# A change to a kernel

A Trainium2 kernel in raw Bass. Each change is traced through the code before it is run; then its result is given, and at the end why.

## The inputs

From the reference program:

~~~python
kernel_name = 'mk_decoder_preln_d2_seqx_r8_a92c1d'
~~~

The reference program's inputs, by name, type and shape:

~~~text
x: float32 [8, 256, 128]
ctx_2048: float32 [8, 256, 256]
mask_BxS2_fk1: float32 [8, 256]
mask_BxS2_ik0: int32 [8, 256]
L0_attn_Wq: float32 [128, 64]
L0_attn_Wk: float32 [128, 64]
L0_attn_Wv: float32 [128, 128]
L0_attn_Wg: float32 [128, 128]
L0_attn_Wgk1: float32 [128, 16]
L0_attn_Wgk2: float32 [16, 64]
L0_attn_bgk2: float32 [64]
L0_attn_norm_w: float32 [16]
L0_attn_Wo: float32 [128, 128]
L0_xattn_W_src: float32 [256, 256]
L0_xattn_b_src: float32 [256]
L0_xattn_W_tgt: float32 [128, 128]
L0_xattn_b_tgt: float32 [128]
L0_xattn_W_out: float32 [128, 256]
L0_xattn_b_out: float32 [128]
L0_ffn_router_w: float32 [128, 8]
L0_ffn_router_b: float32 [8]
L0_ffn_w1: float32 [8, 128, 1024]
L0_ffn_w2: float32 [8, 512, 128]
L1_attn_W_DQ: float32 [128, 32]
L1_attn_W_UQ: float32 [32, 128]
L1_attn_W_QR: float32 [32, 64]
L1_attn_W_DKV: float32 [128, 32]
L1_attn_W_UK: float32 [32, 128]
L1_attn_W_UV: float32 [32, 128]
L1_attn_W_KR: float32 [128, 4]
L1_attn_W_O: float32 [128, 128]
L1_xattn_b: float32 [1]
L1_ffn_w_gate: float32 [128, 8]
L1_ffn_b_gate: float32 [8]
L1_ffn_W1: float32 [8, 128, 512]
L1_ffn_b1: float32 [8, 512]
L1_ffn_W2: float32 [8, 512, 128]
L1_ffn_b2: float32 [8, 128]
~~~

## The kernel

This version passes the check below. Parts that the changes do not touch are left out, as marked.

~~~python
import numpy as np
import concourse.bass as bass
from concourse import mybir
from contextlib import ExitStack
FP32 = mybir.dt.float32
BF16 = mybir.dt.bfloat16
I32 = mybir.dt.int32
U32 = mybir.dt.uint32
ALU = mybir.AluOpType
ACT = mybir.ActivationFunctionType
AX = mybir.AxisListType
B, T, D, DC = 8, 256, 128, 256
P = 128
TILES = B * T // P
QT = 4
QN = QT * P
QUADS = TILES // QT
QB = QN // T
CHUNK = 64
GH, DK, DV = 8, 8, 16
XH, XD = 8, 16
STRIP = 32
XG = XH // 4
Q_PARTS = (0, 0, 0, None, 1, 1, 2)
K_PARTS = (0, 1, 2, None, 0, 1, 0)
SLOT_ROWS = len(Q_PARTS) * XD
ROW_BIAS = 3 * XD
ROW_MAX = ROW_BIAS + 1
MH, MD, MR, ML = 16, 8, 4, 32
MG = MH // 4
EXP, F = 8, 512
SLOTS = 24
EPS = 1e-5
BIG = 1e30
CLIP = 80.0
X_COLS, M_COLS = D + XH, D + MH
CONST_PLAN = [("ident", 128), ("chunk_mask", 128), ("tri", 128), ("ones", 128), ("head_mask", 8),
# ... lines 38 to 41 left out
WEIGHT_PLAN = [("wq", 128), ("wk", 128), ("wv", 128), ("wg", 128), ("wgk1", 16), ("wgk2", 128), ("bgk", 1),
# ... lines 43 to 47 left out
def columns(plan):
    at, out = 0, {}
    for name, n in plan:
        out[name] = (at, n)
        at += n
    return out, at
CC, CN = columns(CONST_PLAN)
WC, WN = columns(WEIGHT_PLAN)
def build(nc, A):
    ctx = ExitStack()
    with ctx:
        def sb(name, shape, dt=FP32):
            return ctx.enter_context(nc.sbuf_tensor(name, shape, dt))
        sems = {}
        def S(name):
            if name not in sems:
                sems[name] = ctx.enter_context(nc.semaphore(name))
            return sems[name]
        cst = sb("cst", [P, CN])
        wts = sb("wts", [P, WN])
        def C(name, rows=P, r0=0):
            a, n = CC[name]
            return cst[r0:r0 + rows, a:a + n]
        def W(name, rows=P, r0=0):
            a, n = WC[name]
            return wts[r0:r0 + rows, a:a + n]
# ... lines 74 to 95 left out
        oT = sb("oT", [P, QN])
        ctxT = sb("ctxT", [P, 2, QN])
        mask_row = sb("mask_row", [P, B * T])
        mask_bias = sb("mask_bias", [1, B * T], BF16)
# ... lines 100 to 102 left out
        mask_i = mask_row[:, :].bitcast(I32)
        qa = sb("qa", [P, MG, QN])
        ka = sb("ka", [P, MG, QN])
        vm = sb("vm", [P, QT, MH, STRIP])
        vx = vm[:, :, 0:XH, :]
# ... lines 108 to 111 left out
        sel_kp = sb("sel_kp", [P, 3, XH, P], BF16)
        q_parts = sb("q_parts", [P, 3, QN], BF16)
        k_parts = sb("k_parts", [P, 3, QN], BF16)
        qs, ks0 = (t[:, :, :].rearrange("p g t -> p (g t)").bitcast(BF16).rearrange("p (h t) -> p h t", h=XH)
                   for t in (qa, ka))
        neg_max = sb("neg_max", [P, QT, XH])
        nm_rest = sb("nm_rest", [P, QT, XH])
        nm_parts = sb("nm_parts", [P, QT, 3, XH], BF16)
        nm_rows = sb("nm_rows", [3 * XH, QN], BF16)
        lr, absz, negz, cum = (
            pT[0:rows, c // 2, c % 2 * QN:(c % 2 + 1) * QN] for c, rows in enumerate((16, P, P, P)))
        eb, enb, ke, kd = (qa[:, g, :] for g in range(MG))
        lat, tq, xo0, xo1 = (t[:, :, :].rearrange("p a b -> p (a b)") for t in (gate, vg, o_sb, o_sq))
# ... lines 125 to 144 left out
        pos = sb("pos", [P, TILES], U32)
        slot_ge = sb("slot_ge", [P, SLOTS, EXP])
        slot_f = sb("slot_f", [P, SLOTS])
        slot_e = sb("slot_e", [P, SLOTS], I32)
        zeros = sb("zeros", [P, D])
        w1 = sb("w1", [P, EXP * 2 * F])
        w2 = sb("w2", [P, EXP * 4 * D])
        ks1 = w2[:, 4 * QN:8 * QN].bitcast(BF16).rearrange("p (h t) -> p h t", h=XH)
        ks = (ks0, ks1)
        w1b, w2b = w1[:, 0:EXP * F], w1[:, EXP * F:2 * EXP * F]
        hidT = pT[:, 0, :].rearrange("p (s f) -> p s f", s=2)
        xs, xsT, ys = (pT[:, 1, k * 256:(k + 1) * 256].rearrange("p (s d) -> p s d", s=2) for k in range(3))
        act_a = am[:, 0, :, :].rearrange("p h i -> p (h i)").rearrange("p (s f) -> p s f", s=2)
        hid = am[:, 1, :, :].rearrange("p h i -> p (h i)").rearrange("p (s f) -> p s f", s=2)
        ps = ctx.enter_context(nc.psum_tensor("ps", [P, 8, 512], FP32))
        def bank(b, rows=P, r0=0):
            return ps[r0:r0 + rows, b, :]
        ident = C("ident")
        block = ctx.enter_context(nc.Block())
        def tri3(ap, k):
            return ap.rearrange("p (a b) -> p a b", a=k)
        def dve_wait(v, sem, value):
            v.wait_ge(sem, value)
            v.memset(unused[0:1, 0:1], 0.0)
        def dve_ln(v, n):
            for j in range(QT):
                v.bn_stats(stats[:, j, :], xq[:, j, :]).then_inc(S("ln_stats"), 1)
            dve_wait(v, S("ln_stats"), (n + 1) * QT)
            for j in range(QT):
                i = v.bn_aggr(mv[:, j, :], stats[:, j, :])
            i.then_inc(S("ln_mv"), 1)
            v.wait_ge(S("ln_rstd"), n + 1)
            v.wait_ge(S("ln_mv"), n + 1)
            for j in range(QT):
                v.tensor_scalar(xn[:, j, :], xq[:, j, :], mv[:, j, 0:1], rstd[:, j:j + 1],
                                ALU.subtract, ALU.mult).then_inc(S("ln_xn"), 1)
        def pool_ln(g, n):
            g.wait_ge(S("ln_mv"), n + 1)
            g.tensor_tensor(ve[:, :], mv[:, :, 1], C("eps")[:, 0:QT], ALU.add).then_inc(S("ln_ve"), 1)
            g.wait_ge(S("ln_ve"), n + 1)
            g.tensor_tensor(rstd[:, :], ve[:, :], C("neg_half")[:, 0:QT], ALU.pow).then_inc(S("ln_rstd"), 1)
        def pe_ln(pe, n, b):
            for j in range(QT):
                pe.wait_ge(S("ln_xn"), n * QT + j + 1)
                i = pe.transpose(bank(b)[:, j * P:(j + 1) * P], xn[:, j, :], ident)
            i.then_inc(S("ln_xnT_ps"), 1)
        def act_ln(a, n, b):
            a.wait_ge(S("ln_xnT_ps"), n + 1)
            a.activation(xnT[:, :], bank(b), ACT.Copy).then_inc(S("ln_xnT"), 1)
# ... lines 194 to 209 left out
            def scores(j):
                pe.wait_ge(S("qe_bd"), n * QT + j + 1)
                if j == 3:
                    pe.wait_ge(S("kdn"), n + 1)
                pe.matmul(bank(j), ke_bd[:, j, :], qe_bd[:, j % 2, :, :], start=True, stop=True)\
                  .then_inc(S("sc_ps"), 1)
            def outputs(j):
                b, t = j // 2, j % 2
                pe.wait_ge(S("am"), 2 * (n * QT + j + 1))
                if j == 2:
                    pe.wait_ge(S("silu"), n + 1)
                for h in range(GH):
                    i = pe.matmul(bank(5 + b, STRIP, STRIP * (h % 4))[:, h // 4 * T + t * P:h // 4 * T + (t + 1) * P],
                                  vx[:, j, h, :], am[:, j % 2, h, :], start=True, stop=True, skip_group_check=True)
                i.then_inc(S("o_ps"), 1)
# ... lines 225 to 270 left out
        def chunks(ap, odd):
            return ap.rearrange("p (j c t) -> p j c t", c=2, t=CHUNK)[:, :, odd, :]
# ... lines 273 to 308 left out
        def dve_gla(v, n):
# ... lines 310 to 327 left out
            eb3 = eb.rearrange("p (c t) -> p c t", t=CHUNK)
            last = eb3[:, :, CHUNK - 1:CHUNK].broadcast_to([P, QN // CHUNK, CHUNK])
            v.tensor_tensor(kd.rearrange("p (c t) -> p c t", t=CHUNK),
                            ke.rearrange("p (c t) -> p c t", t=CHUNK), last, ALU.mult).then_inc(S("kd"), 1)
            def masked(j):
                v.wait_ge(S("sc_ps"), n * QT + j + 1)
                if j >= 2:
                    v.wait_ge(S("o_ps"), n * QT + j - 1)
                for r in (0, CHUNK):
                    v.tensor_tensor(am[r:r + CHUNK, j % 2, :, r:r + CHUNK],
                                    bank(j, CHUNK, r).rearrange("p (h i) -> p h i", h=GH),
                                    C("chunk_mask", CHUNK, r)[:, r:r + CHUNK].unsqueeze(1)
                                    .broadcast_to([CHUNK, GH, CHUNK]), ALU.mult).then_inc(S("am"), 1)
# ... lines 341 to 380 left out
        def pool_gla(g, n):
            g.wait_ge(S("qe"), n + 1)
            for j in range(QT):
                if j >= 2:
                    g.wait_ge(S("sc_ps"), n * QT + j - 1)
                g.tensor_tensor(qe_bd[:, j % 2, :, :],
                                qe[:, j, :].unsqueeze(1).broadcast_to([P, GH, CHUNK]),
                                C("head_mask").unsqueeze(2).broadcast_to([P, GH, CHUNK]), ALU.mult)\
                 .then_inc(S("qe_bd"), 1)
            g.wait_ge(S("silu"), n + 1)
            g4 = gate[:, :, :].rearrange("p a (h d) -> p (a h) d", d=DV)
            g.tensor_tensor(g4, g4, W("norm_w").unsqueeze(1).broadcast_to([P, QT * GH, DV]), ALU.mult)\
             .then_inc(S("gw"), 1)
            for b in range(QB):
                hs = slice(2 * b * GH, 2 * (b + 1) * GH)
                g.wait_ge(S("ss"), QB * n + b + 1)
                g.tensor_tensor(ss[:, hs], ss[:, hs], C("eps")[:, hs], ALU.add).then_inc(S("ss_e"), 1)
                g.wait_ge(S("ss_e"), QB * n + b + 1)
                g.tensor_tensor(rs[:, hs], ss[:, hs], C("neg_half")[:, hs], ALU.pow).then_inc(S("rs"), 1)
        UB = XH // 2
        UX = QB * UB
        def unit(e):
            return e // UB, 2 * (e % UB)
        ORDER = [("M", 0), ("M", 1), ("M", 2), ("M", 3), ("N", 0), ("M", 4), ("M", 5), ("E", 0), ("M", 6),
                 ("E", 1), ("M", 7), ("E", 2), ("N", 1), ("E", 3), ("E", 4), ("E", 5), ("E", 6), ("E", 7)]
        SCORES = [k for k in ORDER if k[0] != "N"]
        def pair(kind, e):
            return 2 * (SCORES.index((kind, e)) % 3)
        PACK_BANKS = {"k": (2, 4, 6, 7, 2, 4, 6, 7), "q": (6, 7, 4, 5, 6, 7, 6, 7)}
        def pe_project(pe, n):
            pe.wait_ge(S("ctx_in"), 16 * (n + 1))
            for half in range(2):
                i = pe.matmul(bank(3), W("x_k")[:, half * P:(half + 1) * P], ctxT[:, half, :],
                              start=(half == 0), stop=(half == 1))
            i.then_inc(S("xk_ps"), 1)
            for j in range(QT):
                o = bank(5)[:, j * P:(j + 1) * P]
                for half in range(2):
                    pe.matmul(o, ctxT[:, half, j * P:(j + 1) * P], W("x_v")[:, half * P:(half + 1) * P],
                              start=(half == 0), stop=False)
                i = pe.matmul(o, C("ones", 1), W("x_vb", 1), start=False, stop=True)
            i.then_inc(S("xv_ps"), 1)
        def pe_pack(pe, side, n, h):
# ... lines 424 to 429 left out
            if side == "q":
                for part, (lo, rows) in enumerate(((0, 64), (64, 32), (96, 16))):
                    i = pe.matmul(bank(banks[h], rows, lo), sel_qp[:, h, lo:lo + rows], q_parts[:, part, :],
                                  start=True, stop=True)
            else:
                for part in range(3):
                    i = pe.matmul(bank(banks[h]), sel_kp[:, part, h, :], k_parts[:, part, :],
                                  start=(part == 0), stop=(part == 2))
            i.then_inc(S(side + "_slots_ps"), 1)
        def pe_keys(pe, n):
            for h in range(XH):
                pe_pack(pe, "k", n, h)
        def pe_xattn(pe, n, layer):
# ... lines 443 to 446 left out
            def before(k):
                at = SCORES.index(k)
                if at == 0:
                    pe.wait_ge(S("mask_row_in"), 16 * (n + 1))
                if at < UB:
                    pe.wait_ge(S("q_slots"), XH * n + 2 * at + 2)
                if at >= 3:
                    kind, e = SCORES[at - 3]
                    pe.wait_ge(S("mx_read" if kind == "M" else "ex_read"), UX * n + e + 1)
            def max_scores(e):
                b, h0 = unit(e)
                before(("M", e))
                for jj in range(2):
                    for qt in range(2):
                        q0 = b * T + qt * P
                        i = pe.matmul(bank(pair("M", e) + jj)[:, qt * T:(qt + 1) * T],
                                      qs[0:SLOT_ROWS, h0 + jj, q0:q0 + P],
                                      kl[0:SLOT_ROWS, h0 + jj, b * T:(b + 1) * T], start=True, stop=True)
                i.then_inc(S("mx_ps"), 1)
            def exp_scores(e):
                b, h0 = unit(e)
                before(("E", e))
                if e % UB == 0:
                    pe.wait_ge(S("max_in"), 48 * (QB * n + b + 1))
                for jj in range(2):
                    for kt in range(2):
                        k0 = b * T + kt * P
                        i = pe.matmul(bank(pair("E", e) + jj)[:, kt * T:(kt + 1) * T],
                                      kl[0:SLOT_ROWS, h0 + jj, k0:k0 + P],
                                      qs[0:SLOT_ROWS, h0 + jj, b * T:(b + 1) * T], start=True, stop=True)
                i.then_inc(S("ex_ps"), 1)
            def max_rows(b):
                pe.wait_ge(S("nm_parts"), QB * n + b + 1)
                for t in range(2):
                    i = pe.matmul(bank(6 + b, 3 * XH)[:, t * P:(t + 1) * P],
                                  nm_parts[:, 2 * b + t, :, :].rearrange("p l h -> p (l h)"), ident_b[:, :],
                                  start=True, stop=True)
                i.then_inc(S("nm_ps"), 1)
            def values(e):
# ... lines 486 to 489 left out
                if e == 0:
                    pe.wait_ge(S("xva"), n + 1)
                for jj in range(2):
                    g, r = (h0 + jj) // 4, STRIP * ((h0 + jj) % 4)
# ... lines 494 to 499 left out
            def to_tokens(b):
                pe.wait_ge(S("xo"), QB * n + b + 1)
                for t in range(2):
                    for g in range(XG):
                        i = pe.matmul(bank(2 + b)[:, t * X_COLS:(t + 1) * X_COLS],
                                      on[b][:, g * T + t * P:g * T + (t + 1) * P],
                                      C("x_sel")[:, g * X_COLS:(g + 1) * X_COLS], start=(g == 0), stop=(g == XG - 1))
                i.then_inc(S("x_tokens"), 1)
# ... lines 508 to 538 left out
        def act_parts(a, side, n, src, scale, ready, count):
            parts = q_parts if side == "q" else k_parts
            a.wait_ge(S(ready), count)
            a.activation(parts[:, 0, :], src, ACT.Copy, scale=scale).then_inc(S(side + "_part0"), 1)
            a.wait_ge(S(side + "_rest"), n + 1)
            a.activation(parts[:, 1, :], rest[side], ACT.Copy).then_inc(S(side + "_part1"), 1)
        def dve_parts(v, side, n, src, scale):
            parts = q_parts if side == "q" else k_parts
            v.wait_ge(S(side + "_part0"), n + 1)
            v.scalar_tensor_tensor(rest[side], src, scale, parts[:, 0, :], ALU.mult, ALU.subtract)\
             .then_inc(S(side + "_rest"), 1)
            v.wait_ge(S(side + "_rest"), n + 1)
            v.wait_ge(S(side + "_part1"), n + 1)
            v.tensor_tensor(parts[:, 2, :], rest[side], parts[:, 1, :], ALU.subtract)\
             .then_inc(S(side + "_part2"), 1)
        def act_slots(a, side, n, layer):
            out, ones = (qs, "q_one") if side == "q" else (ks[layer], "k_ones")
            for h in range(XH):
                a.wait_ge(S(side + "_slots_ps"), XH * n + h + 1)
                a.activation(out[0:SLOT_ROWS, h, :], bank(PACK_BANKS[side][h], SLOT_ROWS), ACT.Identity,
                             bias=C(ones, SLOT_ROWS)).then_inc(S(side + "_slots"), 1)
        def act_key_part(a, part, n, q, layer):
            if part == 1:
                a.wait_ge(S("k_rest"), n + 1)
                a.activation(k_parts[:, 1, :], rest["k"], ACT.Copy).then_inc(S("k_part1"), 1)
                return
            if layer == 0:
                a.wait_ge(S("kf"), n + 1)
            else:
                a.wait_ge(S("k_in"), 16 * (q + 1))
            a.activation(k_parts[:, 0, :], kf if layer == 0 else ctxT[:, 0, :], ACT.Copy)\
             .then_inc(S("k_part0"), 1)
        def dve_keys(v, n, q):
            v.wait_ge(S("xk_ps"), n + 1)
            v.scalar_tensor_tensor(kf, bank(3), W("x_kb"), mask_row[:, bass.ds(q * QN, QN)], ALU.add, ALU.mult)\
             .then_inc(S("kf"), 1)
        def dve_key_parts(v, n, q):
            dve_parts(v, "k", n, kf, 1.0)
            v.wait_ge(S("xv_ps"), n + 1)
            m = mask_col[:, bass.ds(q * QT, QT)].unsqueeze(2).unsqueeze(3).broadcast_to([P, QT, XH, XD])
            v.tensor_tensor(xv[0][:, :, :, 0:XD], bank(5).rearrange("p (a h d) -> p a h d", a=QT, h=XH), m,
                            ALU.mult).then_inc(S("xva"), 1)
        def pool_key_parts(g, n, q):
            g.wait_ge(S("k_part0"), n + 1)
            g.tensor_tensor(rest["k"], ctxT[:, 0, :], k_parts[:, 0, :], ALU.subtract).then_inc(S("k_rest"), 1)
            g.wait_ge(S("k_rest"), n + 1)
            g.wait_ge(S("k_part1"), n + 1)
            g.tensor_tensor(k_parts[:, 2, :], rest["k"], k_parts[:, 1, :], ALU.subtract)\
             .then_inc(S("k_part2"), 1)
        def act_xattn(a, n, q, layer):
            MX = QB * MH // 2
            act_parts(a, "q", n, qf, float(XD) ** -0.5, "qf", n + 1)
            act_slots(a, "q", n, layer)
            if layer == 1:
                a.wait_ge(S("v_in"), 16 * (q + 1))
                a.wait_ge(S("mpv"), MX * (q + 1))
                a.activation(vx[:, :, :, 0:XD], ctxT[:, 1, :].rearrange("p (a h d) -> p a h d", a=QT, h=XH),
                             ACT.Copy).then_inc(S("xva"), 1)
            def copy_values(b):
                a.wait_ge(S("pv"), UX * n + UB * (b + 1))
                a.activation(on[b], bank(6 + b), ACT.Copy).then_inc(S("xo"), 1)
# ... lines 600 to 622 left out
        def dve_xattn(v, n, q, layer):
            cols = bass.ds(q * QN, QN)
            if layer == 0:
                v.wait_ge(S("xq_ps"), n + 1)
                v.scalar_tensor_tensor(qf, bank(1), W("x_qb"), mask_row[:, cols], ALU.add, ALU.mult)\
                 .then_inc(S("qf"), 1)
            else:
                v.wait_ge(S("ln_xnT"), 3 * n + 2)
                hb = has[:, bass.ds(q * QB, QB)].unsqueeze(2).broadcast_to([P, QB, T])
                v.tensor_tensor(tri3(qf, QB), tri3(xnT[:, :], QB), hb, ALU.mult).then_inc(S("qf"), 1)
            v.wait_ge(S("qf"), n + 1)
            dve_parts(v, "q", n, qf, float(XD) ** -0.5)
            STEPS = 4 + layer
            def minus_max(b):
                step = [layer * 4 * QB * QUADS + STEPS * (QB * q + b)]
                def done(i):
                    step[0] += 1
                    i.then_inc(S("nm_step"), 1)
                    v.wait_ge(S("nm_step"), step[0])
# ... lines 642 to 671 left out
            for b in range(QB):
                xb = xq[:, 2 * b:2 * b + 2, :]
                if layer == 0:
                    v.wait_ge(S("xout_ps"), QB * n + b + 1)
                    v.tensor_tensor(xb, xb, bank(b)[:, 0:T].rearrange("p (a d) -> p a d", a=2), ALU.add)\
                     .then_inc(S("x2"), 1)
                else:
                    v.wait_ge(S("xon"), QB * n + b + 1)
                    v.tensor_tensor(xb, xb, gate[:, 2 * b:2 * b + 2, :], ALU.add).then_inc(S("x2"), 1)
            v.wait_ge(S("x2"), QB * (n + 1))
        def sp_xattn(sp, n, q, layer):
            sp.wait_ge(S("k_slots"), XH * (n + 1))
            sp.dma_start(ks[layer][ROW_BIAS:ROW_BIAS + 1, :, :],
                         mask_bias[:, bass.ds(q * QN, QN)].unsqueeze(1).broadcast_to([1, XH, QN]))\
              .then_inc(S("mask_row_in"), 16)
            for b in range(QB):
                sp.wait_ge(S("nm_rows"), QB * n + b + 1)
                for part in range(3):
                    sp.dma_start(qs[ROW_MAX + part:ROW_MAX + part + 1, :, b * T:(b + 1) * T],
                                 nm_rows[part * XH:(part + 1) * XH, b * T:(b + 1) * T]).then_inc(S("max_in"), 16)
        MU = MH // 2
        MX = QB * MU
        p_part = [pT[:, c // 2, c % 2 * 512:(c % 2 + 1) * 512] for c in range(4)]
        m_on = [xo0, xo1] + [pT[:, 0, c * 512:(c + 1) * 512] for c in range(2)]
        M_RING = 4
        key_ring = w2[:, 0:M_RING * 2 * T].rearrange("p (u j t) -> p u j t", u=M_RING, j=2)
        def m_head(u, jj):
            hp = u % MU
            return u // MU, hp // 2, STRIP * (2 * (hp % 2) + jj)
        def m_pair(u):
            return 2 * (u % 2)
        def m_bank(b, g):
            return 4 + 2 * b + g // 2
# ... lines 705 to 741 left out
            def values(u):
                b, hp = u // MU, u % MU
                pe.wait_ge(S("mp"), MX * n + u + 1)
                for jj in range(2):
                    r, g = STRIP * (2 * (hp % 2) + jj), hp // 2
                    o = bank(m_bank(b, g), STRIP, r)[:, g % 2 * T:(g % 2 + 1) * T]
                    p = pT[:, u % 3, jj * 512:jj * 512 + 3 * P]
                    pe.matmul(o, vm[:, 2 * b, 2 * hp + jj, :], p[:, 0:T], start=True, stop=False,
                              skip_group_check=True)
                    i = pe.matmul(o[:, P:T], vm[:, 2 * b + 1, 2 * hp + jj, :], p[:, T:T + P], start=False,
                                  stop=True, skip_group_check=True)
                i.then_inc(S("mpv"), 1)
# ... lines 754 to 788 left out
            def copy_values(b):
                a.wait_ge(S("mpv"), MX * n + MU * (b + 1))
                for c in range(2 * b, 2 * b + 2):
                    a.activation(m_on[c], bank(4 + c), ACT.Copy).then_inc(S("mo"), 1)
            def ring(u):
                if u >= M_RING:
                    a.wait_ge(S("ms_ps"), MX * n + u - M_RING + 1)
                for jj in range(2):
                    b, g, r = m_head(u, jj)
                    i = a.activation(key_ring[r:r + STRIP, u % M_RING, jj, :],
                                     ka[r:r + STRIP, g, b * T:(b + 1) * T], ACT.Copy)
                i.then_inc(S("key_ring"), 1)
# ... lines 801 to 819 left out
            def rope(name):
                return C(name).unsqueeze(1).broadcast_to([P, QB, T])
# ... lines 822 to 856 left out
        def pe_router(pe, n, layer):
            pe.wait_ge(S("ln_xnT"), 3 * n + 3)
            for j in range(QT):
                i = pe.matmul(bank(1)[:, j * EXP:(j + 1) * EXP], xnT[:, j * P:(j + 1) * P],
                              W("r%d_w" % layer), start=True, stop=True)
            i.then_inc(S("lg_ps"), 1)
        def dve_router(v, n, q, layer):
            tiles = bass.ds(q * QT, QT)
            v.wait_ge(S("lg_ps"), n + 1)
            v.tensor_tensor(lg[:, tiles, :], bank(1)[:, 0:QT * EXP].rearrange("p (a e) -> p a e", a=QT),
                            W("r%d_b" % layer).unsqueeze(1).broadcast_to([P, QT, EXP]), ALU.add)\
             .then_inc(S("lg"), 1)
            v.tensor_copy(x_all[:, tiles, :], xq[:, :, :]).then_inc(S("x_saved"), 1)
            v.wait_ge(S("xn_saved"), n + 1)
        def act_router(a, n, q):
            a.wait_ge(S("ln_xn"), QT * 3 * (n + 1))
            a.activation(xn_all[:, bass.ds(q * QT, QT), :], xn[:, :, :], ACT.Copy).then_inc(S("xn_saved"), 1)
        def pe_sort(pe, layer):
            pe.wait_ge(S("onehot"), layer + 1)
            oh = onehot[:, :, :].rearrange("p t e -> p (t e)")
            pe.matmul(bank(0)[:, 0:P], C("tri"), oh, start=True, stop=True)
            pe.matmul(bank(1)[:, 0:P], C("ones"), oh, start=True, stop=True).then_inc(S("rank_ps"), 1)
        def act_sort(a, layer):
            a.wait_ge(S("lless"), layer + 1)
            a.activation(lex[:, :, :], lg[:, :, :], ACT.Exp).then_inc(S("lex"), 1)
        SORT_STEPS = 18
        def dve_sort(v, layer):
            step = [layer * SORT_STEPS]
            def done(i):
                step[0] += 1
                i.then_inc(S("sort"), 1)
                v.wait_ge(S("sort"), step[0])
            def over(ap, shape, axis):
                return ap.unsqueeze(axis).broadcast_to(shape)
# ... lines 891 to 923 left out
            if layer == 0:
                v.memset(slot_f[:, :], 0.0).then_inc(S("ys"), 2)
                v.wait_ge(S("ys"), 2)
            se = [P, SLOTS, EXP]
            done(v.tensor_tensor(slot_ge[:, :, :], over(C("slot_iota"), se, 2), over(ends[:, :], se, 1), ALU.is_ge))
            done(v.tensor_reduce(slot_f[:, :], slot_ge[:, :, :], AX.X, ALU.add))
            if layer == 0:
                for s in range(2):
                    v.memset(ys[:, s, :], 0.0).then_inc(S("y_out%d" % s), 16)
            v.tensor_scalar(slot_e[:, :], slot_f[:, :], float(EXP - 1), None, ALU.min).then_inc(S("slots"), 1)
        TURNS = SLOTS // 2
        def pool_scatter(g, layer):
            g.wait_ge(S("pos"), layer + 1)
            g.wait_ge(S("xn_saved"), QUADS * (layer + 1))
            g.wait_ge(S("zeroed"), 16)
            for t in range(TILES):
                g.indirect_dma_start(A["sorted_x"], bass.IndirectOffsetOnAxis(ap=pos[:, t:t + 1], axis=0),
                                     xn_all[:, t, :], None).then_inc(S("scattered"), 16)
        def pool_gather(g, layer):
            for s in range(2):
                g.wait_ge(S("y_out%d" % s), 16 * ((layer + 1) * TURNS + 1))
            for t in range(TILES):
                g.indirect_dma_start(xn_all[:, t, :], None, A["sorted_y"],
                                     bass.IndirectOffsetOnAxis(ap=pos[:, t:t + 1], axis=0))\
                 .then_inc(S("gathered"), 16)
        def sp_experts(sp, layer):
            sp.wait_ge(S("scattered"), 16 * TILES * (layer + 1))
            for s in range(2):
                sp.dma_start(xs[:, s, :], A["sorted_x"][s * P:(s + 1) * P, :]).then_inc(S("xs_in%d" % s), 16)
            with sp.Fori(0, TURNS - 1) as i:
                n = i + layer * TURNS
                for s in range(2):
                    sp.wait_ge(S("xsT_ps"), 2 * n + s + 1)
                    sp.dma_start(xs[:, s, :], A["sorted_x"][bass.ds((i * 2 + 2 + s) * P, P), :])\
                      .then_inc(S("xs_in%d" % s), 16)
                for s in range(2):
                    sp.wait_ge(S("ys"), 2 * n + s + 3)
                    sp.dma_start(A["sorted_y"][bass.ds((i * 2 + s) * P, P), :], ys[:, s, :])\
                      .then_inc(S("y_out%d" % s), 16)
            for s in range(2):
                sp.wait_ge(S("ys"), 2 * TURNS * (layer + 1) + 1 + s)
                sp.dma_start(A["sorted_y"][(SLOTS - 2 + s) * P:(SLOTS - 1 + s) * P, :], ys[:, s, :])\
                  .then_inc(S("y_out%d" % s), 16)
        def pe_experts(pe, layer):
            pe.wait_ge(S("slots"), layer + 1)
            pe.wait_ge(S("w_in"), 32 * (layer + 1))
            with pe.Fori(0, TURNS) as i:
                n = i + layer * TURNS
                es = [pe.value_load(slot_e[0:1, bass.ds(i * 2 + s, 1)], min_val=0, max_val=EXP - 1)
                      for s in range(2)]
                for s in range(2):
                    pe.wait_ge(S("ys"), 2 * n + s + 1)
                    pe.wait_ge(S("xs_in%d" % s), 16 * (n + 1))
                    pe.transpose(bank(4 * s)[:, 0:P], xs[:, s, :], ident).then_inc(S("xsT_ps"), 1)
                for s in range(2):
                    pe.wait_ge(S("xsT"), 2 * n + s + 1)
                    if layer == 0:
                        for half in range(2):
                            k = pe.matmul(bank(4 * s + 1 + half), xsT[:, s, :],
                                          w1[:, bass.ds(es[s] * (2 * F) + half * F, F)], start=True, stop=True)
                    else:
                        k = pe.matmul(bank(4 * s + 1), xsT[:, s, :], w1b[:, bass.ds(es[s] * F, F)],
                                      start=True, stop=True)
                    k.then_inc(S("h_ps"), 1)
                for s in range(2):
                    pe.wait_ge(S("hid"), 2 * n + s + 1)
                    for j in range(4):
                        k = pe.transpose(bank(4 * s + 3)[:, j * P:(j + 1) * P], hid[:, s, j * P:(j + 1) * P], ident)
                    k.then_inc(S("hT_ps"), 1)
                for s in range(2):
                    pe.wait_ge(S("hidT"), 2 * n + s + 1)
                    wsrc = w2 if layer == 0 else w2b
                    for j in range(4):
                        k = pe.matmul(bank(4 * s)[:, 0:D], hidT[:, s, j * P:(j + 1) * P],
                                      wsrc[:, bass.ds(es[s] * (4 * D) + j * D, D)], start=(j == 0), stop=(j == 3))
                    k.then_inc(S("y_ps"), 1)
        def act_experts(a, layer):
            a.wait_ge(S("slots"), layer + 1)
            with a.Fori(0, TURNS) as i:
                n = i + layer * TURNS
                if layer == 1:
                    es = [a.value_load(slot_e[0:1, bass.ds(i * 2 + s, 1)], min_val=0, max_val=EXP - 1)
                          for s in range(2)]
                for s in range(2):
                    a.wait_ge(S("xsT_ps"), 2 * n + s + 1)
                    a.activation(xsT[:, s, :], bank(4 * s)[:, 0:P], ACT.Copy).then_inc(S("xsT"), 1)
                for s in range(2):
                    a.wait_ge(S("h_ps"), 2 * n + s + 1)
                    if layer == 0:
                        a.activation(act_a[:, s, :], bank(4 * s + 1), ACT.Silu).then_inc(S("silu_a"), 1)
                    else:
                        a.activation(hid[:, s, :], bank(4 * s + 1), ACT.Copy).then_inc(S("hid"), 1)
                for s in range(2):
                    a.wait_ge(S("hT_ps"), 2 * n + s + 1)
                    if layer == 0:
                        a.activation(hidT[:, s, :], bank(4 * s + 3), ACT.Copy).then_inc(S("hidT"), 1)
                    else:
                        for j in range(4):
                            k = a.activation(hidT[:, s, j * P:(j + 1) * P], bank(4 * s + 3)[:, j * P:(j + 1) * P],
                                             ACT.Relu, bias=W("b1")[:, bass.ds(es[s] * 4 + j, 1)])
                        k.then_inc(S("hidT"), 1)
        def dve_experts(v, layer):
            v.wait_ge(S("slots"), layer + 1)
            with v.Fori(0, TURNS) as i:
                n = i + layer * TURNS
                if layer == 1:
                    es = [v.value_load(slot_e[0:1, bass.ds(i * 2 + s, 1)], min_val=0, max_val=EXP - 1)
                          for s in range(2)]
                if layer == 0:
                    for s in range(2):
                        v.wait_ge(S("silu_a"), 2 * n + s + 1)
                        v.tensor_tensor(hid[:, s, :], bank(4 * s + 2), act_a[:, s, :], ALU.mult)\
                         .then_inc(S("hid"), 1)
                for s in range(2):
                    v.wait_ge(S("y_ps"), 2 * n + s + 1)
                    v.wait_ge(S("y_out%d" % s), 16 * (n + 1))
                    if layer == 0:
                        v.tensor_copy(ys[:, s, :], bank(4 * s)[:, 0:D]).then_inc(S("ys"), 1)
                    else:
                        v.tensor_tensor(ys[:, s, :], bank(4 * s)[:, 0:D], W("b2")[:, bass.ds(es[s] * D, D)],
                                        ALU.add).then_inc(S("ys"), 1)
        def dve_combine(v, q, layer):
            tiles = bass.ds(q * QT, QT)
            y = xn_all[:, tiles, :]
            p = prob[:, tiles].unsqueeze(2).broadcast_to([P, QT, D])
            v.wait_ge(S("gathered"), 16 * TILES * (layer + 1))
            if layer == 0:
                v.wait_ge(S("x_saved"), QUADS + q)
            v.tensor_tensor(y, y, p, ALU.mult).then_inc(S("yp"), 1)
            v.wait_ge(S("yp"), q + layer * QUADS + 1)
            out = xq[:, :, :] if layer == 0 else x_all[:, tiles, :]
            v.tensor_tensor(out, y, x_all[:, tiles, :], ALU.add).then_inc(S("x_next"), 1)
        @block.sync
        def _(sp):
            sp.dma_start(cst[:, :], A["consts"]).then_inc(S("consts_in"), 16)
            sp.dma_start(wts[:, :], A["weights"]).then_inc(S("weights_in"), 16)
            sp.dma_start(xq[:, :, :], A["x"][:, 0:QT, :]).then_inc(S("x_in"), 16)
            sp.dma_start(mask_row[:, :], A["mask"].broadcast_to([P, B * T])).then_inc(S("mask_in"), 16)
            sp.dma_start(mask_col[:, :], A["mask_col"]).then_inc(S("mask_in"), 16)
            sp.dma_start(ctxT[:, :, :], A["ctxT"][:, :, 0:QN]).then_inc(S("ctx_in"), 16)
            sp.wait_ge(S("zeros"), 1)
            sp.dma_start(A["sorted_x"].rearrange("(s p) d -> p s d", p=P),
                         zeros[:, :].unsqueeze(1).broadcast_to([P, SLOTS, D])).then_inc(S("zeroed"), 16)
            sp.dma_start(w1[:, :], A["w1_0"]).then_inc(S("w_in"), 16)
            sp.dma_start(w2[:, :], A["w2_0"]).then_inc(S("w_in"), 16)
            sp.dma_start(x_all[:, QT:, :], A["x"][:, QT:, :]).then_inc(S("x_in"), 16)
            with sp.Fori(0, QUADS - 1) as q:
                sp.wait_ge(S("xv_ps"), q + 1)
                sp.dma_start(ctxT[:, :, :], A["ctxT"][:, :, bass.ds((q + 1) * QN, QN)]).then_inc(S("ctx_in"), 16)
                sp_xattn(sp, q, q, 0)
            sp_xattn(sp, QUADS - 1, QUADS - 1, 0)
            sp.wait_ge(S("x_saved"), QUADS)
            sp.dma_start(mask_i[:, :],
                         A["mask_i"].broadcast_to([P, B * T])).then_inc(S("mask_in"), 16)
            sp_experts(sp, 0)
            sp.wait_ge(S("y_ps"), SLOTS)
            sp.dma_start(w1b, A["w1_1"]).then_inc(S("w_in"), 16)
            sp.dma_start(w2b, A["w2_1"]).then_inc(S("w_in"), 16)
            with sp.Fori(0, QUADS) as q:
                sp.wait_ge(S("k_part2"), QUADS + q)
                sp.wait_ge(S("xva"), QUADS + q)
                sp.dma_start(ctxT[:, 0, :], A["ctxT"][:, 0, bass.ds(q * QN, QN)]).then_inc(S("k_in"), 16)
                sp.dma_start(ctxT[:, 1, :].rearrange("p (a d) -> p a d", a=QT),
                             A["ctxv"][:, bass.ds(q * QT, QT), :]).then_inc(S("v_in"), 16)
                sp_xattn(sp, q + QUADS, q, 1)
            sp_experts(sp, 1)
            with sp.Fori(0, QUADS) as q:
                sp.wait_ge(S("x_next"), QUADS + q + 1)
                sp.dma_start(A["out"][:, bass.ds(q * QT, QT), :], x_all[:, bass.ds(q * QT, QT), :]).then_inc(S("out_written"), 16)
            sp.wait_ge(S("out_written"), 16 * QUADS)
        @block.gpsimd
        def _(g):
            g.memset(zeros[:, :], 0.0).then_inc(S("zeros"), 1)
            g.memset(am[:, :, :, :], 0.0).then_inc(S("cleared"), 1)
            g.memset(ke_bd[:, :, :], 0.0).then_inc(S("cleared"), 1)
            g.memset(sel_kp[:, :, :, :], 0.0).then_inc(S("cleared"), 1)
            g.memset(sel_qp[:, :, :], 0.0).then_inc(S("cleared"), 1)
            g.memset(vm[:, :, :, :], 1.0).then_inc(S("filled"), 1)
            g.wait_ge(S("consts_in"), 16)
            g.wait_ge(S("weights_in"), 16)
            with g.Fori(0, QUADS) as q:
                pool_ln(g, 3 * q)
                pool_gla(g, q)
                pool_ln(g, 3 * q + 1)
                pool_ln(g, 3 * q + 2)
            pool_scatter(g, 0)
            g.wait_ge(S("y_ps"), SLOTS)
            g.memset(w2[:, 0:8 * T], 0.0).then_inc(S("ring_clear"), 1)
            pool_key_parts(g, QUADS, 0)
            pool_gather(g, 0)
            def quad(q, last):
                n = q + QUADS
                for k in range(3):
                    pool_ln(g, 3 * n + k)
                if not last:
                    g.wait_ge(S("x2"), QB * (n + 1))
                    pool_key_parts(g, n + 1, q + 1)
            with g.Fori(0, QUADS - 1) as q:
                quad(q, False)
            quad(QUADS - 1, True)
            pool_scatter(g, 1)
            pool_gather(g, 1)
        @block.scalar
        def _(a):
            a.wait_ge(S("consts_in"), 16)
            a.wait_ge(S("weights_in"), 16)
            a.wait_ge(S("cleared"), 2)
            def quad(q, layer, last):
                n = q + layer * QUADS
                act_slots(a, "k", n, layer)
                act_ln(a, 3 * n, 0)
                act_gla(a, q) if layer == 0 else act_mla(a, q)
                act_ln(a, 3 * n + 1, 0)
                act_xattn(a, n, q, layer)
                if layer == 1 and not last:
                    act_key_part(a, 0, n + 1, q + 1, 1)
                act_ln(a, 3 * n + 2, 0)
                if layer == 0 and not last:
                    act_key_part(a, 0, n + 1, q + 1, 0)
                act_router(a, n, q)
                if not last:
                    act_key_part(a, 1, n + 1, q + 1, layer)
            for layer in range(2):
                for part in range(2):
                    act_key_part(a, part, layer * QUADS, 0, layer)
                with a.Fori(0, QUADS - 1) as q:
                    quad(q, layer, False)
                quad(QUADS - 1, layer, True)
                act_sort(a, layer)
                act_experts(a, layer)
                if layer == 0:
                    a.wait_ge(S("ring_clear"), 1)
        @block.tensor
        def _(pe):
            pe.wait_ge(S("consts_in"), 16)
            pe.wait_ge(S("weights_in"), 16)
            pe.wait_ge(S("selections"), 8)
            def quad(q, layer, last):
                n = q + layer * QUADS
                pe_keys(pe, n)
                pe_ln(pe, 3 * n, 0)
                pe_gla(pe, q) if layer == 0 else pe_mla(pe, q)
                pe_ln(pe, 3 * n + 1, 0)
                pe_xattn(pe, n, layer)
                if layer == 0 and not last:
                    pe.wait_ge(S("x2"), QB * (n + 1))
                    pe_project(pe, n + 1)
                pe_ln(pe, 3 * n + 2, 0)
                pe_router(pe, n, layer)
            pe_project(pe, 0)
            for layer in range(2):
                with pe.Fori(0, QUADS - 1) as q:
                    quad(q, layer, False)
                quad(QUADS - 1, layer, True)
                pe_sort(pe, layer)
                pe_experts(pe, layer)
        @block.vector
        def _(v):
            v.wait_ge(S("filled"), 1)
            v.wait_ge(S("consts_in"), 16)
            v.wait_ge(S("weights_in"), 16)
            v.wait_ge(S("cleared"), 4)
            v.tensor_copy(ident_b[:, :], ident).then_inc(S("selections"), 1)
            dims = ident.rearrange("p (h d) -> p h d", h=XH)
            for slot, (qp, kp) in enumerate(zip(Q_PARTS, K_PARTS)):
                if qp is not None:
                    at = slice(slot * XD, (slot + 1) * XD)
                    v.tensor_copy(sel_qp[:, :, at], dims)
                    v.tensor_copy(sel_kp[:, kp, :, at], dims).then_inc(S("selections"), 1)
            v.wait_ge(S("mask_in"), 32)
            v.tensor_scalar(mask_bias[:, :], mask_row[0:1, :], 1.0, BIG, ALU.subtract, ALU.mult)\
             .then_inc(S("selections"), 1)
            v.wait_ge(S("selections"), 8)
            dve_keys(v, 0, 0)
            dve_key_parts(v, 0, 0)
            v.wait_ge(S("x_in"), 32)
            def quad(q, last):
                dve_ln(v, 3 * q)
                dve_gla(v, q)
                dve_ln(v, 3 * q + 1)
                dve_xattn(v, q, q, 0)
                dve_ln(v, 3 * q + 2)
                if not last:
                    dve_keys(v, q + 1, q + 1)
                dve_router(v, q, q, 0)
                if not last:
                    v.wait_ge(S("x_saved"), q + 1)
                    v.tensor_copy(xq[:, :, :], x_all[:, bass.ds((q + 1) * QT, QT), :]).then_inc(S("x_out"), 1)
                    dve_key_parts(v, q + 1, q + 1)
                    v.wait_ge(S("x_out"), q + 1)
            with v.Fori(0, QUADS - 1) as q:
                quad(q, False)
            quad(QUADS - 1, True)
            dve_sort(v, 0)
            v.wait_ge(S("mask_in"), 48)
            v.tensor_copy(mask_row[:, :], mask_i[:, :]).then_inc(S("mask1"), 1)
            v.wait_ge(S("mask1"), 1)
            m3 = mask_row[:, :].rearrange("p (b t) -> p b t", b=B)
            v.tensor_reduce(has[:, :], m3, AX.X, ALU.max).then_inc(S("mask1"), 1)
            v.wait_ge(S("mask1"), 2)
            v.tensor_scalar(nothas[:, :], has[:, :], -1.0, 1.0, ALU.mult, ALU.add).then_inc(S("mask1"), 1)
            v.wait_ge(S("mask1"), 3)
# ... lines 1226 to 1230 left out
            dve_experts(v, 0)
            with v.Fori(0, QUADS) as q:
                n = q + QUADS
                dve_combine(v, q, 0)
# ... lines 1235 to 1242 left out
            dve_experts(v, 1)
            with v.Fori(0, QUADS) as q:
                dve_combine(v, q, 1)
def constants():
    c = np.zeros((P, CN), np.float32)
    def put(name, a, r0=0):
        at, n = CC[name]
        a = np.asarray(a, np.float32)
        c[r0:r0 + a.shape[0], at:at + n] = a.reshape(a.shape[0], n)
# ... lines 1252 to 1258 left out
    put("block_mask", k[:, None] // DK == (p // DV)[None])
    put("reset", np.broadcast_to(np.arange(QN) % CHUNK != 0, (P, QN)))
    lim = np.where(p[:, None] <= p[None], CLIP, -BIG)
    put("clip_mask", lim)
# ... lines 1263 to 1271 left out
    put("q_rope", np.concatenate([np.tile(cos4, (MH, 1)), np.tile(sin4, (MH, 1))]))
    def to_tokens(heads, size):
        sel = np.zeros((P, heads // 4, D + heads), np.float32)
        for h in range(heads):
            for d in range(size):
                sel[STRIP * (h % 4) + d, h // 4, h * size + d] = 1.0
            sel[STRIP * (h % 4) + XD, h // 4, D + h] = 1.0
        return sel
# ... lines 1280 to 1289 left out
    put("iota8m", np.broadcast_to(e - EXP, (P, EXP)))
    put("slot_iota", np.broadcast_to(np.arange(SLOTS), (P, SLOTS)))
    put("scan_reset", np.broadcast_to(np.arange(P) % TILES != 0, (P, P)))
    put("neg_half", np.full((P, 32), -0.5))
# ... lines 1294 to 1298 left out
def weights(I):
    w = np.zeros((P, WN), np.float32)
    def put(name, a):
        at, n = WC[name]
        w[0:a.shape[0], at:at + n] = a.reshape(a.shape[0], n)
    def strips(m, heads, size, rows=P, r0=0):
        out = np.zeros((rows, heads // 4, 4, STRIP), np.float32)
        out[r0:r0 + m.shape[0], :, :, 0:size] = m.reshape(m.shape[0], heads // 4, 4, size)
        return out.reshape(rows, heads // 4, P)
    swap = np.arange(MR) ^ 1
    put("wq", np.tile(I["L0_attn_Wq"], (1, 2)))
    put("wk", np.tile(I["L0_attn_Wk"], (1, 2)))
# ... lines 1311 to 1313 left out
    put("wgk2", np.tile(I["L0_attn_Wgk2"], (1, 2)))
    put("bgk", np.tile(I["L0_attn_bgk2"], 2)[:, None])
# ... lines 1316 to 1352 left out
def kernel(**inputs):
    import numpy as np
    import concourse.bacc as bacc
    from concourse import mybir
    from concourse.bass_utils import run_bass_kernel_spmd
    I = {k: np.asarray(v) for k, v in inputs.items()}
    ctx = I["ctx_2048"].reshape(TILES, P, DC)
    ctxT = I["ctx_2048"].reshape(B * T, 2, P).transpose(2, 1, 0)
    arrays = {
        "x": I["x"].reshape(TILES, P, D).transpose(1, 0, 2),
        "ctxT": ctxT,
        "ctxv": ctx[:, :, D:].transpose(1, 0, 2),
        "mask": I["mask_BxS2_fk1"].reshape(1, B * T),
        "mask_col": I["mask_BxS2_fk1"].reshape(TILES, P).T,
# ... lines 1367 to 1375 left out
    feed, A = {}, {}
    for name, a in arrays.items():
        a = np.ascontiguousarray(a)
        feed["in_" + name] = a
        A[name] = nc.dram_tensor("in_" + name, a.shape, mybir.dt.from_np(a.dtype), kind="ExternalInput").ap()
    for name in ("sorted_x", "sorted_y"):
        A[name] = nc.dram_tensor(name, (SLOTS * P, D), mybir.dt.float32, kind="Internal").ap()
    A["out"] = nc.dram_tensor("out_x", (P, TILES, D), mybir.dt.float32, kind="ExternalOutput").ap()
# ... lines 1384 to 1388 left out
~~~

## The check

Each version is built for the chip and then run in the instruction-level simulator with its race detector on. The run must end, and the outputs must be finite and agree with the reference within bounds. A version can fail by a data race, a semaphore race, a deadlock, NaN or inf, wrong values, a read of memory that it has not written, or a refusal by the build. The simulator fills memory that was never written with NaN and refuses most reads of bytes that still belong to an earlier tile.

## Change 1, to the kernel above

~~~diff
--- before.py
+++ after.py
@@ -1053,6 +1053,12 @@
             v.wait_ge(S("yp"), q + layer * QUADS + 1)
             out = xq[:, :, :] if layer == 0 else x_all[:, tiles, :]
             v.tensor_tensor(out, y, x_all[:, tiles, :], ALU.add).then_inc(S("x_next"), 1)
+        def sp_context(sp, q):
+            sp.wait_ge(S("k_part2"), QUADS + q)
+            sp.wait_ge(S("xva"), QUADS + q)
+            sp.dma_start(ctxT[:, 0, :], A["ctxT"][:, 0, bass.ds(q * QN, QN)]).then_inc(S("k_in"), 16)
+            sp.dma_start(ctxT[:, 1, :].rearrange("p (a d) -> p a d", a=QT),
+                         A["ctxv"][:, bass.ds(q * QT, QT), :]).then_inc(S("v_in"), 16)
         @block.sync
         def _(sp):
             sp.dma_start(cst[:, :], A["consts"]).then_inc(S("consts_in"), 16)
@@ -1072,6 +1078,7 @@
                 sp.dma_start(ctxT[:, :, :], A["ctxT"][:, :, bass.ds((q + 1) * QN, QN)]).then_inc(S("ctx_in"), 16)
                 sp_xattn(sp, q, q, 0)
             sp_xattn(sp, QUADS - 1, QUADS - 1, 0)
+            sp_context(sp, 0)
             sp.wait_ge(S("x_saved"), QUADS)
             sp.dma_start(mask_i[:, :],
                          A["mask_i"].broadcast_to([P, B * T])).then_inc(S("mask_in"), 16)
@@ -1079,13 +1086,10 @@
             sp.wait_ge(S("y_ps"), SLOTS)
             sp.dma_start(w1b, A["w1_1"]).then_inc(S("w_in"), 16)
             sp.dma_start(w2b, A["w2_1"]).then_inc(S("w_in"), 16)
-            with sp.Fori(0, QUADS) as q:
-                sp.wait_ge(S("k_part2"), QUADS + q)
-                sp.wait_ge(S("xva"), QUADS + q)
-                sp.dma_start(ctxT[:, 0, :], A["ctxT"][:, 0, bass.ds(q * QN, QN)]).then_inc(S("k_in"), 16)
-                sp.dma_start(ctxT[:, 1, :].rearrange("p (a d) -> p a d", a=QT),
-                             A["ctxv"][:, bass.ds(q * QT, QT), :]).then_inc(S("v_in"), 16)
+            with sp.Fori(0, QUADS - 1) as q:
                 sp_xattn(sp, q + QUADS, q, 1)
+                sp_context(sp, q + 1)
+            sp_xattn(sp, 2 * QUADS - 1, QUADS - 1, 1)
             sp_experts(sp, 1)
             with sp.Fori(0, QUADS) as q:
                 sp.wait_ge(S("x_next"), QUADS + q + 1)
@@ -1106,10 +1110,11 @@
                 pool_gla(g, q)
                 pool_ln(g, 3 * q + 1)
                 pool_ln(g, 3 * q + 2)
+            g.wait_ge(S("x2"), QB * QUADS)
+            pool_key_parts(g, QUADS, 0)
             pool_scatter(g, 0)
             g.wait_ge(S("y_ps"), SLOTS)
             g.memset(w2[:, 0:8 * T], 0.0).then_inc(S("ring_clear"), 1)
-            pool_key_parts(g, QUADS, 0)
             pool_gather(g, 0)
             def quad(q, last):
                 n = q + QUADS
@@ -1143,12 +1148,15 @@
                 act_router(a, n, q)
                 if not last:
                     act_key_part(a, 1, n + 1, q + 1, layer)
+            for part in range(2):
+                act_key_part(a, part, 0, 0, 0)
             for layer in range(2):
-                for part in range(2):
-                    act_key_part(a, part, layer * QUADS, 0, layer)
                 with a.Fori(0, QUADS - 1) as q:
                     quad(q, layer, False)
                 quad(QUADS - 1, layer, True)
+                if layer == 0:
+                    for part in range(2):
+                        act_key_part(a, part, QUADS, 0, 1)
                 act_sort(a, layer)
                 act_experts(a, layer)
                 if layer == 0:
~~~

### Trace

1. The diff, hunk by hunk.
- `sp_context(sp, q)` is new: waits on `k_part2` and `xva`, then two DMAs into `ctxT[:, 0, :]` and `ctxT[:, 1, :]`, incrementing `k_in` and `v_in`.
- Sync: `sp_context(sp, 0)` now follows the last layer-0 `sp_xattn`, ahead of the mask DMA and `sp_experts(sp, 0)`.
- Sync, layer 1: the loop runs three trips of `sp_xattn` then `sp_context(q + 1)`, with a peeled last `sp_xattn`.
- Pool: `pool_key_parts(g, QUADS, 0)` moves from after the `y_ps` wait to before `pool_scatter(g, 0)`, behind `g.wait_ge(S("x2"), QB * QUADS)`.
- ACT: the two `act_key_part(a, part, QUADS, 0, 1)` calls move from after `act_experts` and `ring_clear` to before `act_sort(a, 0)`.

2. Constants: TILES = 16, QUADS = 4, QB = 2, SLOTS = 24, TURNS = 12. The new x2 wait is for 8, and DVE adds two per layer-0 quad, so it reaches exactly 8 at the end of quad 3's cross-attention.

3. Does the early DMA overwrite `ctxT` while it is read? Layer 0 reads it in `pe_project`, last for n = 3. `sp_context(sp, 0)` waits for `k_part2` >= 4 and `xva` >= 4. The fourth `xva` comes from `dve_key_parts(v, 3, 3)`, which follows `v.wait_ge(S("xv_ps"), n + 1)` at 4. Each of those `xv_ps` increments follows the PE reads of both halves. The previous ctx DMA was awaited by PE through `ctx_in` >= 64. Both overlaps close there.

4. Layer-1 trips. q = 0: `sp_xattn(4)`, then `sp_context(1)` waits for `k_part2` >= 5 and `xva` >= 5. q = 2: `sp_context(3)` waits for 7 and 7. The peeled call is n = 7. Four loads in total: one early and three in the loop, so `k_in` and `v_in` reach 64 as before. The order of operations in layer 1 equals the old one, rotated by one.

5. Can the early key split deadlock? ACT part 0 waits for `k_in` >= 16, which SP issues after `sp_xattn(3)`; that needs only quad 3's `nm_rows` and `k_slots`. Pool finishes `pool_ln(11)`, sees x2 = 8, waits for `k_part0` >= 5, and raises `k_rest` to 5. ACT then passes part 1 and raises `k_part1` to 5. Pool finishes `k_part2` = 5 and goes on to scatter. DVE's sort needs `lex` from ACT, which comes after part 1 and depends on no Pool scatter. There is no cycle.

6. Can counters shared between DVE and Pool be met by the wrong increment? `k_rest` and `k_part2` get 1 to 4 from DVE and 5 from Pool. Pool's fifth depends on `k_part0` = 5, therefore on `k_in`, therefore on SP having seen `k_part2` >= 4. ACT's own `k_rest` >= 4 wait precedes its part 0 in program order. PE's quad-3 work precedes x2 = 8. Each old wait is finished before the fifth increment.

7. `k_parts` contents: the last layer-0 reader is `pe_keys(pe, 3)`. ACT passed `act_slots(a, "k", 3, 0)`, which waits for `k_slots_ps` up to 32, before writing part 0. Pool's write to part 2 follows `k_part1` = 5. The contents must survive the layer-0 experts. The printed expert views are of `pT`, `am`, `w1`, `w2` and `W(...)`, none of them `k_parts`. The declaration of `rest` and the sort temporaries are left out, so an alias there cannot be judged.

8. Which orderings went with the removed placement? Formerly the chain to `k_part2` = 5 was: `sp_experts(sp, 0)`, whose tail waits for `ys` >= 25 and `ys` >= 26, then `k_in`, then ACT `k_part0`, then Pool `k_part2`. So `k_part2` = 5 used to imply that DVE had done every layer-0 `ys` copy. Now `k_part2` = 5 arrives before the experts begin and implies nothing about them.

9. Does PE still need that implication? After `pe_experts(pe, 0)`, PE enters `quad(0, 1, False)` and immediately runs `pe_keys(pe, 4)`. `PACK_BANKS["k"]` is (2, 4, 6, 7, 2, 4, 6, 7), so h = 0 writes bank 2 and h = 1 writes bank 4 in full, all partitions.

10. Last users of these banks in turn i = 11, layer 0.
- Bank 2 and bank 6: DVE reads them for `hid`; PE waited `hid` >= 24 before its transposes. Ordered.
- Bank 7: ACT reads it for `hidT`; PE waited `hidT` >= 24. Ordered.
- Bank 4: PE writes the y result for s = 1 and increments `y_ps` to 24. DVE then runs `v.tensor_copy(ys[:, s, :], bank(4 * s)[:, 0:D])`, which brings `ys` to 26.

11. Which PE wait covers that last read of bank 4? Inside the loop `pe.wait_ge(S("ys"), 2 * n + s + 1)` reaches at most 2 * 11 + 1 + 1 = 24. With two initial increments from the memset of `slot_f`, 24 means the copies of turn 10 only. There is no next trip to wait for 25 and 26. Between the final y matmul and `pe_keys(pe, 4)` no printed PE wait exists.

12. DVE can be held back further: before the copy it waits `y_out1` >= 16 * 12, the completion of the store of the previous turn's `ys`. The Trainium skill's DMA page gives a fixed cost of about 2 µs per DMA, so the read may come well after `y_ps` = 24. PE meanwhile has three matmuls into bank 2 ahead of bank 4.

13. Does another semaphore reach PE indirectly? ACT's `ring_clear` wait holds ACT only, and it derives from `y_ps`, not from `ys`. `k_slots` from ACT would matter only on reusing a bank at h >= 4, after h = 1 has written bank 4. The opening lines of `pe_pack`, where its waits stand, are left out; a wait there on `k_part2` >= 5 is now already satisfied. Only an unseen wait that follows, directly or through other semaphores, from DVE's last `ys` copy could order the pair.

14. What would the collision be? The Trainium skill's PSUM page says that a TensorE write and a VectorE read in the same bank and quadrant at once raise PSUM_COLLISION, and that the hardware does not arbitrate. It is also a plain write-after-read conflict on the y values.

15. Remaining places. ACT's key slots for layer 1 write `ks1` inside `w2` only after `ring_clear` and new `k_slots_ps`, so the PE reads of `w2` are past. `pe_ln(pe, 12, 0)` writes bank 0 after `ln_xn` from DVE's later work, which follows the bank 0 copy. Pool's zeroing of `w2[:, 0:8 * T]` keeps its `y_ps` wait. Operands and engines are unchanged.

16. Weighing: buffers, counts and progress close. The open access is `pe_keys(pe, 4)`, h = 1, writing bank 4 against DVE's last layer-0 `ys` copy, whose ordering hung on the moved chain. Unless the hidden part of `pe_pack` waits on something else, a race report on PSUM bank 4 is to be expected.

Verdict before the run: it fails with a data race (chance of passing: 22 in 100).

### Result

The version failed with a data race.

~~~text
PsumBankConflict: PSUM bank conflict (core 0): DVE READ(ps) and the earlier PE WRITE(ps) both use PSUM bank 4, partitions 0-31, and nothing orders them: the earlier instruction is PE instruction #1404 and engine DVE is only synchronized with PE instructions through #1398.
Prior Instruction I-2595 :  PE Matmult out=[dt.float32@ps_set+2048:[[4096, 128], [1, 512]]] in=[dt.bfloat16@k_parts_set+1024:[[1536, 128], [1, 512]], dt.bfloat16@sel_kp_set+2176:[[3072, 128], [1, 128]]] start_tensor_calc=False stop_tensor_calc=True tile_size=(128, 128) tile_position=(0, 0)  update:S[k_slots_ps]++1
Current Instruction I-4371 : DVE TensorCopy wait:S[y_out1]>=R[DVE_tmp_4365] out=[dt.float32@pT_set+1664:[[3072, 128], [1, 128]]] in=[dt.float32@ps_set+2048:[[4096, 128], [1, 128]]]  update:S[ys]++1
~~~

## Trying a fix

Step 11 found this: PE #1404, the `k_slots_ps` matmul into PSUM bank 4, is unordered with DVE's `ys` copy I-4371, DVE knowing PE only through #1398. PE needs `ys` >= 2 * TURNS + 2 = 26 before `pe_keys`; waiting there keeps the early key split.

~~~diff
--- before.py
+++ after.py
@@ -1186,4 +1186,6 @@
                 pe_sort(pe, layer)
                 pe_experts(pe, layer)
+                if layer == 0:
+                    pe.wait_ge(S("ys"), 2 * TURNS + 2)
         @block.vector
         def _(v):
~~~

The slot memset gives `ys` 2 and 24 copies bring it to 26, so the wait covers the last read of bank 4. DVE's last copies need only `y_ps` and SP's earlier stores, neither held by PE's new wait, and the next `ys` increment needs later PE matmuls. The remaining risk is a second race that the first report hid, in the left-out `rest` aliases or the layer-1 setup; it seems small. Chance of passing: 86 in 100.

The patched version passed the check.

The run confirms that the order of `ys` before `pe_keys` was what the check missed, and it showed no second race; the patched version was not run on a chip. The patch cures the fault and keeps the early key split. It gives up an overlap: the h = 0 matmuls into bank 2 now wait too, though only h = 1 needs the last copy. The wait could stand between those two heads; that placement was not run.

## Why change 1 failed

Two engines that use one PSUM bank and quadrant need an order, as the Trainium skill's PSUM page states. Before the change, `k_in` rose only after `sp_experts(sp, 0)` had seen both last copies, and the key parts carried that order on to PE, likely through a wait in the unprinted head of `pe_pack`. A chip would be exposed too: overlap raises `PSUM_COLLISION`, and an earlier PE write replaces y (not run).

The trace in hindsight. The forecast was right, by the cause the message reports. Step 11 decided it, and step 8 found the chain that had hidden it. One statement is false: step 6, "PE's quad-3 work precedes x2 = 8". `pe_ln(pe, 3 * n + 2, 0)` and `pe_router` of quad 3 follow it, though the key and projection work does precede it. Steps 9 to 13 left the unprinted start of `pe_pack` open; the result settles that nothing there orders the pair. Step 7's doubt about aliases of `rest` stays without a printed line, though the patched version keeps that placement and passes.

To carry over. When a load or input preparation is moved earlier across a phase, list every access, read or write, that the old chain of semaphores also held back. For each PSUM bank, compare the last in-loop wait of the writer with the final count of the reader; where it falls short, some other chain of waits must order the pair.
